# A change to a kernel

A Trainium2 kernel in raw Bass. Each change is traced through the code before it is run; then its result is given, and at the end why.

## The inputs

From the reference program:

~~~python
kernel_name = 'mk_decoder_postln_d2_seqx_r4_4818c7'
~~~

The reference program's inputs, by name, type and shape:

~~~text
x: float32 [32, 128, 256]
ctx_1024: float32 [32, 128, 256]
L0_attn_Wg: float32 [256, 256]
L0_attn_bg: float32 [256]
L0_attn_Wv: float32 [256, 256]
L0_attn_bv: float32 [256]
L0_attn_Wo: float32 [256, 256]
L0_attn_bo: float32 [256]
L0_xattn_Wq: float32 [256, 256]
L0_xattn_bq: float32 [256]
L0_xattn_Wk: float32 [256, 256]
L0_xattn_bk: float32 [256]
L0_xattn_Wv: float32 [256, 256]
L0_xattn_bv: float32 [256]
L0_xattn_Wo: float32 [256, 256]
L0_xattn_bo: float32 [256]
L0_ffn_w_int8: int32 [256, 256]
L0_ffn_weight_scale: float32 []
L0_ffn_bias: float32 [256]
L1_attn_ln_w: float32 [256]
L1_attn_ln_b: float32 [256]
L1_attn_v_w: float32 [512, 256]
L1_attn_v_b: float32 [512]
L1_attn_mx_w: float32 [1152, 256]
L1_attn_mx_b: float32 [1152]
L1_attn_h_w: float32 [256, 512]
L1_attn_h_b: float32 [256]
L1_attn_qk_gamma: float32 [2, 128]
L1_attn_qk_beta: float32 [2, 128]
L1_attn_ema_delta: float32 [256, 16, 1]
L1_attn_ema_alpha: float32 [256, 16, 1]
L1_attn_ema_beta: float32 [256, 16, 1]
L1_attn_ema_gamma: float32 [256, 16]
L1_attn_ema_omega: float32 [256]
L1_attn_rb_alpha: float32 [1, 128]
L1_attn_rb_beta: float32 [1, 128]
L1_xattn_Wq: float32 [1024, 256]
L1_xattn_bq: float32 [1024]
L1_xattn_Wk: float32 [1024, 256]
L1_xattn_bk: float32 [1024]
L1_xattn_Wv: float32 [1024, 256]
L1_xattn_bv: float32 [1024]
L1_xattn_Wo: float32 [256, 1024]
L1_xattn_bo: float32 [256]
L1_ffn_router_w: float32 [8, 256]
L1_ffn_w1: float32 [8, 256, 1024]
L1_ffn_w2: float32 [8, 1024, 256]
~~~

## The kernel

This version passes the check below. Parts that the changes do not touch are left out, as marked.

~~~python
import math
from contextlib import ExitStack
import numpy as np
import concourse.bass as bass
from concourse import mybir
F32 = mybir.dt.float32
BF16 = mybir.dt.bfloat16
I32 = mybir.dt.int32
U32 = mybir.dt.uint32
ALU = mybir.AluOpType
ACT = mybir.ActivationFunctionType
AX = mybir.AxisListType
P = 128
B, S, D = 32, 128, 256
TILES = B * S // P
H = 16
HALF = H // 2
HD = D // H
LN_EPS = 1e-5
def pipeline(eng, rounds, unroll, steps, depth=2):
# ... lines 21 to 35 left out
def item_done(eng, sem, n, inc=1):
    eng.wait_ge(sem, (n + 1) * inc)
def slot_free(eng, sem, n, depth, inc=1):
    if type(n) is int and n < depth:
        return
    eng.wait_ge(sem, (n + (1 - depth)) * inc)
class Kit:
    def __init__(self, nc, stack, name):
        self.nc, self.stack, self.name, self.sems = nc, stack, name, []
    def sb(self, name, shape, dt=F32):
        return self.stack.enter_context(self.nc.sbuf_tensor(f"{self.name}_{name}", shape, dt))
    def ps(self, name, shape, dt=F32):
        return self.stack.enter_context(self.nc.psum_tensor(f"{self.name}_{name}", shape, dt))
    def sem(self, name):
        handle = self.stack.enter_context(self.nc.semaphore(f"{self.name}_{name}"))
        self.sems.append(handle.num)
        return handle
# ... lines 53 to 58 left out
            def _(sp):
                for first, last in zip(firsts, lasts):
                    sp.sem_clear(range(first, last + 1))
# ... lines 62 to 69 left out
def identity_f32(nc, pool, t, made):
    pool.memset(t[:, :], 0.0).then_inc(made, 1)
    pool.wait_ge(made, 1)
    pool.affine_select(out=t[:, :], in_=t[:, :], compare_op=ALU.not_equal, fill=1.0, base=0,
                       pattern=[[-1, P]], channel_multiplier=1).then_inc(made, 1)
def l0_attn(nc, x_in, wgv, bgv, att_out):
    with ExitStack() as stack:
        kit = Kit(nc, stack, "l0a")
# ... lines 78 to 82 left out
        ident = kit.sb("ident", [P, P])
# ... lines 84 to 87 left out
        kit = Kit(nc, stack, "l0ap")
# ... lines 89 to 91 left out
        xt = kit.sb("xt", [P, 2, D])
# ... lines 93 to 95 left out
        ps_t = [kit.ps(f"ps_t{u}", [P, D]) for u in range(2)]
        ps_gv = [kit.ps(f"ps_gv{u}", [P, 2 * D]) for u in range(2)]
        w_loaded, b_loaded, made = kit.sem("w_loaded"), kit.sem("b_loaded"), kit.sem("ident_made")
        x_loaded = [kit.sem(f"x_loaded{u}") for u in range(2)]
        xt_ready, xt_copied, gv_ready = kit.sem("xt_ready"), kit.sem("xt_copied"), kit.sem("gv_ready")
# ... lines 101 to 108 left out
                def load(k, u):
                    slot_free(sp, xt_ready, 2 * k + u, 2)
                    sp.dma_start(x[:, u, :], x_in[2 * k + u, :, :]).then_inc(x_loaded[u], 16)
# ... lines 112 to 135 left out
                def copy_xt(k, u):
                    n = 2 * k + u
                    item_done(act, xt_ready, n)
                    slot_free(act, gv_ready, n, 2)
                    act.activation(xt[:, u, :], ps_t[u][:, :], ACT.Copy).then_inc(xt_copied, 1)
# ... lines 141 to 180 left out
        kit = Kit(nc, stack, "l0ah")
# ... lines 182 to 364 left out
                def store(k, u):
                    item_done(sp, normalised, 2 * k + u)
                    sp.dma_start(att_out[k, :, u * P:(u + 1) * P], o[:, u, :, :].rearrange("p h d -> p (h d)")).then_inc(o_stored[u], 16)
# ... lines 368 to 373 left out
        self.stats = kit.sb("ln_stats", [P, 2, 6])
        self.mv = kit.sb("ln_mv", [P, 2, 2])
        self.ve = kit.sb("ln_ve", [P, 2, 1])
        self.rstd = kit.sb("ln_rstd", [P, 2, 1])
        self.half = kit.sb("ln_half", [P, 1])
        self.spare = kit.sb("ln_spare", [P, 1])
        self.eps = kit.sb("ln_eps", [P, 1])
        self.half_set = kit.sem("ln_half_set")
        self.stats_done, self.mv_done = kit.sem("ln_stats_done"), kit.sem("ln_mv_done")
        self.ve_done, self.rstd_done = kit.sem("ln_ve_done"), kit.sem("ln_rstd_done")
    def preset(self, pool):
        pool.memset(self.half[:, :], -0.5).then_inc(self.half_set, 1)
        pool.memset(self.eps[:, :], LN_EPS).then_inc(self.half_set, 1)
        pool.wait_ge(self.half_set, 2)
# ... lines 388 to 400 left out
    def apply(self, dve, out, r, n, u, normed):
        item_done(dve, self.rstd_done, n)
        dve.tensor_scalar(out, r, self.mv[:, u, 0:1], self.rstd[:, u, :], ALU.subtract, ALU.mult).then_inc(normed, 1)
# ... lines 404 to 407 left out
        kit = Kit(nc, stack, name)
        ident = kit.sb("ident", [P, P])
# ... lines 410 to 412 left out
        at = kit.sb("at", [P, 2, feats])
# ... lines 414 to 417 left out
        ps_t = [kit.ps(f"ps_t{u}", [P, feats]) for u in range(2)]
        ps_y = [kit.ps(f"ps_y{u}", [P, D]) for u in range(2)]
        w_loaded, b_loaded, made = kit.sem("w_loaded"), kit.sem("b_loaded"), kit.sem("ident_made")
        a_loaded = [kit.sem(f"a_loaded{u}") for u in range(2)]
        x_loaded = [kit.sem(f"x_loaded{u}") for u in range(2)]
        stored = [kit.sem(f"stored{u}") for u in range(2)]
        transposed, at_copied, projected = kit.sem("transposed"), kit.sem("at_copied"), kit.sem("projected")
        x_biased, residual_done, normed = kit.sem("x_biased"), kit.sem("residual_done"), kit.sem("normed")
        norm = NormSteps(kit)
# ... lines 427 to 466 left out
                def store(k, u):
                    n = 2 * k + u
                    item_done(act, normed, n)
                    act.dma_start(x_out[n, :, :], y[:, u, :]).then_inc(stored[u], 16)
# ... lines 471 to 483 left out
                def root(k, u):
                    norm.root(pool, 2 * k + u, u, normed)
# ... lines 486 to 496 left out
                def apply(k, u):
                    n = 2 * k + u
                    slot_free(dve, stored[u], k, 1, 16)
                    norm.apply(dve, y[:, u, :], r[:, u, :], n, u, normed)
# ... lines 501 to 504 left out
        kit = Kit(nc, stack, "l0x")
        ident = kit.sb("ident", [P, P])
# ... lines 507 to 522 left out
        ps_t = kit.ps("ps_t", [P, 4, P])
# ... lines 524 to 556 left out
                def load(k, b):
                    for c, src in enumerate((x_in, ctx)):
                        slot_free(sp, xct_ready, k, 2)
                        sp.dma_start(xc[:, b, c, :], src[k, :, :]).then_inc(xc_loaded[c][b], 16)
                def store(n, k, b, u):
                    item_done(sp, normalised, n)
                    sp.dma_start(att_out[k, :, u * P:(u + 1) * P],
                                 o[:, u, :, :].rearrange("p h d -> p (h d)")).then_inc(o_stored[u], 16)
# ... lines 565 to 690 left out
def l0_ffn(nc, x_in, w_int, w_scale, bias_row, x_out):
    magic = 1.5 * 2.0 ** 23
    with ExitStack() as stack:
        kit = Kit(nc, stack, "ffn")
        ident = kit.sb("ident", [P, P])
# ... lines 696 to 705 left out
        half = kit.sb("half", [P, 1])
        xs = kit.sb("xs", [P, 2, D])
# ... lines 708 to 711 left out
        ps_t = [kit.ps(f"ps_t{u}", [P, D], BF16) for u in range(2)]
        ps_y = [kit.ps(f"ps_y{u}", [P, D]) for u in range(2)]
# ... lines 714 to 719 left out
        x_loaded = [kit.sem(f"x_loaded{u}") for u in range(2)]
        stored = [kit.sem(f"stored{u}") for u in range(2)]
        norm = NormSteps(kit)
        with nc.Block() as block:
# ... lines 724 to 752 left out
                def root(k, u):
                    norm.root(pool, 2 * k + u, u, normed)
# ... lines 755 to 772 left out
                def store(k, u):
                    n = 2 * k + u
                    item_done(act, normed, n)
                    act.dma_start(x_out[n, :, :], y[:, u, :]).then_inc(stored[u], 16)
# ... lines 777 to 799 left out
            def _(dve):
# ... lines 801 to 836 left out
                def apply(k, u):
                    n = 2 * k + u
                    slot_free(dve, stored[u], k, 1, 16)
                    norm.apply(dve, y[:, u, :], r[:, u, :], n, u, normed)
                pipeline(dve, TILES // 2, 2, [(0, statistics), (2, residual), (0, quantise), (3, apply)])
        kit.clear_semaphores()
L, BM, Z, HV, NE = B, S, 128, 512, 16
BQ = P // L
def mega_norm(nc, x_in, ln_w, ln_b, xn_out):
    with ExitStack() as stack:
        kit = Kit(nc, stack, "mn")
# ... lines 848 to 852 left out
        wb_loaded, normed, scaled, shifted = (kit.sem(n) for n in ("wb_loaded", "normed", "scaled", "shifted"))
        x_loaded = [kit.sem(f"x_loaded{u}") for u in range(2)]
        stored = [kit.sem(f"stored{u}") for u in range(2)]
        norm = NormSteps(kit)
        with nc.Block() as block:
            @block.sync
            def _(sp):
                sp.dma_start(wb[:, 0, :], bcast(ln_w)).then_inc(wb_loaded, 16)
                sp.dma_start(wb[:, 1, :], bcast(ln_b)).then_inc(wb_loaded, 16)
                def load(k, u):
                    n = 2 * k + u
                    slot_free(sp, normed, n, 2)
                    sp.dma_start(x[:, u, :], x_in[n, :, :]).then_inc(x_loaded[u], 16)
                pipeline(sp, TILES // 2, 2, [(0, load)])
            @block.vector
            def _(dve):
                def statistics(k, u):
                    n = 2 * k + u
                    item_done(dve, x_loaded[u], k, 16)
                    norm.statistics(dve, x[:, u, :], n, u, normed)
                def apply(k, u):
                    n = 2 * k + u
                    slot_free(dve, scaled, n, 2)
                    norm.apply(dve, xh[:, u, :], x[:, u, :], n, u, normed)
                pipeline(dve, TILES // 2, 2, [(0, statistics), (1, apply)])
            @block.gpsimd
            def _(pool):
                norm.preset(pool)
                pool.wait_ge(wb_loaded, 32)
                def root(k, u):
                    norm.root(pool, 2 * k + u, u, normed)
# ... lines 884 to 893 left out
            def _(act):
                def store(k, u):
                    n = 2 * k + u
                    item_done(act, shifted, n)
                    act.dma_start(xn_out[n, :, :], y[:, u, :]).then_inc(stored[u], 16)
# ... lines 899 to 902 left out
def mega_conv(nc, xn, ema, gamma, omega, toep, mx_out):
    G, CH = 4, D // 4
    with ExitStack() as stack:
        kit = Kit(nc, stack, "mc")
# ... lines 907 to 912 left out
        lag = kit.sb("lag", [P, L])
# ... lines 914 to 919 left out
        xg = kit.sb("xg", [P, BM, CH])
        o = kit.sb("o", [P, BM, CH])
        ps = [kit.ps(f"ps{i}", [P, 4, BM]) for i in range(2)]
# ... lines 923 to 928 left out
        with nc.Block() as block:
# ... lines 930 to 951 left out
            def _(pool):
                pool.iota(lag[:, :], pattern=[[1, L]], base=0, channel_multiplier=0,
                          allow_small_or_imprecise_dtypes=True).then_inc(lag_set, 1)
                pool.memset(kp[:, :, 0:L - 1], 0.0).then_inc(pad_zeroed, 1)
                pool.memset(t[:, :, :], 0.0).then_inc(t_zeroed, 1)
# ... lines 957 to 1007 left out
def mega_attn(nc, x_in, xn_in, mx_in, m, x_out):
    with ExitStack() as stack:
        kit = Kit(nc, stack, "ma")
        ident = kit.sb("ident", [P, P])
# ... lines 1012 to 1029 left out
        xt = kit.sb("xt", [P, 2, 4, P])
# ... lines 1031 to 1041 left out
        ps_t = kit.ps("ps_t", [P, 4, P])
# ... lines 1043 to 1045 left out
        ps_h = kit.ps("ps_h", [P, HV])
# ... lines 1047 to 1060 left out
        x_loaded = [kit.sem(f"x_loaded{u}") for u in range(2)]
        stored = [kit.sem(f"stored{u}") for u in range(2)]
        norm = NormSteps(kit)
# ... lines 1064 to 1067 left out
        with nc.Block() as block:
            @block.sync
            def _(sp):
# ... lines 1071 to 1078 left out
                def load(k, u):
                    n = 2 * k + u
                    for c, src in enumerate((xn_in, mx_in)):
                        slot_free(sp, xt_ready, n, 2)
                        sp.dma_start(xin[:, u, c, :], tiles(src)[n, :, :, :]).then_inc(xin_loaded[c][u], 16)
                def load_x(k, u):
                    n = 2 * k + u
                    slot_free(sp, diff_done, n, 2)
                    slot_free(sp, x_doubled, n, 2)
                    sp.dma_start(x[:, u, :], tiles(x_in)[n, :, :, :]).then_inc(x_loaded[u], 16)
                def store(k, u):
                    n = 2 * k + u
                    item_done(sp, normed, n)
                    sp.dma_start(tiles(x_out)[n, :, :, :], y[:, u, :]).then_inc(stored[u], 16)
# ... lines 1093 to 1096 left out
            def _(pool):
# ... lines 1098 to 1109 left out
                def root(k, u):
                    norm.root(pool, 2 * k + u, u, normed)
                pipeline(pool, TILES // 2, 2, [(1, add_hb), (2, double_x), (2, root)])
            @block.scalar
            def _(act):
                def copy_xt(k, u):
# ... lines 1116 to 1145 left out
                def copy_et(k, u):
# ... lines 1147 to 1149 left out
                    act.activation(et[:, u, :], ps_e[:, :], ACT.Copy).then_inc(et_copied, 1)
# ... lines 1151 to 1158 left out
            def _(dve):
                dve.wait_ge(w_loaded, 13 * 16)
# ... lines 1161 to 1192 left out
                def gate(k, u):
# ... lines 1194 to 1216 left out
                def softmax_max(k, u):
# ... lines 1218 to 1222 left out
                    dve.tensor_reduce(st[:, u, 0:1], s[:, u, :], AX.X, ALU.max, negate=True).then_inc(maxed, 1)
# ... lines 1224 to 1236 left out
                def mix(k, u):
# ... lines 1238 to 1245 left out
                    dve.scalar_tensor_tensor(out=gx[:, u, :], in0=h2[:, u, :], scalar=0.5, in1=x[:, u, :],
                                             op0=ALU.mult, op1=ALU.subtract).then_inc(diff_done, 1)
# ... lines 1248 to 1259 left out
                def apply(k, u):
                    n = 2 * k + u
                    slot_free(dve, stored[u], k, 1, 16)
                    norm.apply(dve, y[:, u, :], r[:, u, :], n, u, normed)
# ... lines 1264 to 1266 left out
            def _(pe):
                pe.wait_ge(made, 2)
# ... lines 1269 to 1271 left out
                pe.wait_ge(w_loaded, 13 * 16)
# ... lines 1273 to 1280 left out
                def attend(k, u):
# ... lines 1282 to 1285 left out
                    pe.matmul(ps_h[:, :], et[:, u, :], v2[:, u, :], start=True, stop=True).then_inc(attended, 1)
# ... lines 1287 to 1298 left out
                def transpose_e(k, u):
# ... lines 1300 to 1302 left out
                    pe.transpose(ps_e[:, :], e[:, u, :], ident[:, :]).then_inc(e_transposed, 1)
# ... lines 1304 to 1323 left out
def l1_xattn(nc, x_in, ctx, w, att_out):
# ... lines 1325 to 1331 left out
    with ExitStack() as stack:
        kit = Kit(nc, stack, "l1x")
        ident = kit.sb("ident", [P, P])
# ... lines 1335 to 1347 left out
        ps_t = kit.ps("ps_t", [P, 4, P])
# ... lines 1349 to 1362 left out
        with nc.Block() as block:
            @block.gpsimd
            def _(pool):
                identity_f32(nc, pool, ident, made)
            @block.sync
            def _(sp):
# ... lines 1369 to 1373 left out
                def load(t, b):
                    for c, src in enumerate((x_in, ctx)):
                        slot_free(sp, xct_ready, t, 2)
                        sp.dma_start(xc[:, b, c, :], src[t, :, :]).then_inc(xc_loaded[c][b], 16)
                def store(n, t, b, j, s):
                    item_done(sp, normalised, n)
                    sp.dma_start(att_out[t, :, QF * j:QF * j + QF],
                                 o[:, s, :, :].rearrange("p h d -> p (h d)")).then_inc(o_stored[s], 16)
# ... lines 1382 to 1385 left out
            def _(pe):
                pe.wait_ge(made, 2)
# ... lines 1388 to 1424 left out
                def apply(n, t, b, j, s):
# ... lines 1426 to 1436 left out
            def _(act):
                def copy_xct(t, b):
                    item_done(act, xct_ready, t)
                    slot_free(act, v_projected, UNITS * t + UNITS - 1, 2 * UNITS)
                    act.activation(xct[:, b, :, :].rearrange("p a n -> p (a n)"),
                                   ps_t[:, :, :].rearrange("p a n -> p (a n)"), ACT.Copy).then_inc(xct_copied, 1)
# ... lines 1443 to 1446 left out
                def copy_et(n, t, b, j, s):
                    item_done(act, e_transposed, n)
                    slot_free(act, applied, n, 2)
                    act.activation(et[:, s, :, :], ps_e[:, :, :], ACT.Copy).then_inc(et_copied, 1)
                pipeline(act, rounds, 2 * UNITS, [(3, per_unit8(copy_et)), (0, per_tile8(copy_xct)), (2, per_unit8(exponentials))])
            @block.vector
            def _(dve):
                dve.memset(va[:, :, :, W:W + 1], 1.0).then_inc(ones_set, 1)
                dve.wait_ge(weights_loaded, 5 * 16)
                def add_bias(n, t, b, j, s):
                    item_done(dve, qk_projected, n)
                    slot_free(dve, scored, n, 2)
                    dve.tensor_tensor(qkt[:, s, :, :, :], ps_qk[s][:, :, :, :],
                                      b_qk[:, j, :, :].unsqueeze(3).to_broadcast([P, 2, 2, P]), ALU.add).then_inc(qk_biased, 1)
# ... lines 1461 to 1464 left out
                def shift(n, t, b, j, s):
                    item_done(dve, scored, n)
                    dve.tensor_reduce(st[:, s, 0, :], ps_s[:, :, 0:2, :], AX.X, ALU.max).then_inc(maxed, 1)
                    item_done(dve, maxed, n)
                    slot_free(dve, exped, n, 2)
                    dve.tensor_tensor(sx[:, s, :, :].rearrange("p (r g) j -> p r g j", g=2), ps_s[:, :, 0:2, :],
                                      st[:, s, 0, :].rearrange("p (r g) -> p r g", g=2).unsqueeze(3).to_broadcast([P, 2, 2, P]),
                                      ALU.subtract).then_inc(shifted, 1)
# ... lines 1473 to 1477 left out
                    slot_free(dve, o_stored[s], n // 2, 1, 16)
                    dve.tensor_tensor(o[:, s, :, :], po[:, :, 0:W], spread(st[:, s, 1, :], W), ALU.mult).then_inc(normalised, 1)
                pipeline(dve, rounds, 2 * UNITS, [(2, per_unit8(shift)), (1, per_unit8(add_bias)), (3, per_unit8(normalise))])
# ... lines 1481 to 1495 stand in the diff
        ident = kit.sb("ident", [P, P])
# ... lines 1497 to 1506 stand in the diff
        top = kit.sb("top", [P, 2, TILES])
        pick = kit.sb("pick", [P, TILES])
        gk = kit.sb("gk", [P, 5, TILES])
# ... lines 1510 to 1525 stand in the diff
                identity_f32(nc, pool, ident, made)
                pool.memset(ones[:, :], 1.0).then_inc(preset, 1)
# ... lines 1528 to 1590 stand in the diff
                    count[0] += 1
                    dve.wait_ge(step, count[0])
                def over_experts(a):
                    return a.unsqueeze(2).to_broadcast([P, TILES, EXPERTS])
# ... lines 1595 to 1612 left out
                then(dve.tensor_copy(run[0][:, :, :, :], ps_c[:, :, :, :]))
                shift, a = 1, 0
                while shift < TILES:
                    then(dve.tensor_copy(run[1 - a][:, :, 0:shift, :], run[a][:, :, 0:shift, :]))
# ... lines 1617 to 1731 stand in the diff
    attention_output(nc, "l0ao", att0, t["wo0"], t["bo0"], t["x"], x1)
    att1 = nc.dram_tensor("att1", (TILES, P, D), F32, kind="Internal").ap()
    l0_xattn(nc, x1, t["ctx"], t["xwq"], t["xwk"], t["xwv"], t["xbq"], t["xbk"], t["xbv"], att1)
    attention_output(nc, "l0xo", att1, t["xwo"], t["xbo"], x1, x2)
    l0_ffn(nc, x2, t["fw"], t["fs"], t["fb"], x3)
    xn, mx = (nc.dram_tensor(n, (L, BM, D), F32, kind="Internal").ap() for n in ("xn", "mx"))
    toep = nc.dram_tensor("toep", (L, D, L), F32, kind="Internal").ap()
    mega_norm(nc, x3, t["mlnw"], t["mlnb"], xn)
    mega_conv(nc, xn, t["ema"], t["emag"], t["emao"], toep, mx)
    mega_attn(nc, x3, xn, mx, {k[1:]: v for k, v in t.items() if k[0] == "m"}, x4)
# ... lines 1742 to 1748 stand in the diff
    def a(name):
        return np.asarray(inputs[name])
    def padded(w):
        wide = np.zeros(w.shape[:-1] + (H, 32), w.dtype)
        wide[..., :HD] = w.reshape(w.shape[:-1] + (H, HD))
# ... lines 1754 to 1766 left out
    half = Z // 2
# ... lines 1768 to 1771 left out
    arrays |= {
# ... lines 1773 to 1779 left out
        "mzp": np.concatenate([mb[None, D:D + Z], a("L1_attn_qk_gamma"), a("L1_attn_qk_beta")]).T,
        "mrot": rot.astype(np.float32), "msame": same.astype(np.float32),
        "mab": np.stack([ab, np.roll(ab, half, axis=1)], axis=1).transpose(2, 0, 1),
    }
    bqk = np.stack([a("L1_xattn_bq"), a("L1_xattn_bk")]).reshape(2, 4, 2, P)
# ... lines 1785 to 1791 stand in the diff
    t = {k: nc.dram_tensor(f"in_{k}", v.shape, mybir.dt.from_np(v.dtype), kind="ExternalInput").ap()
         for k, v in arrays.items()}
    out = nc.dram_tensor("out_0", (B, S, D), F32, kind="ExternalOutput").ap()
# ... lines 1795 to 1797 left out
~~~

## The check

Each version is built for the chip and then run in the instruction-level simulator with its race detector on. The run must end, and the outputs must be finite and agree with the reference within bounds. A version can fail by a data race, a semaphore race, a deadlock, NaN or inf, wrong values, a read of memory that it has not written, or a refusal by the build. The simulator fills memory that was never written with NaN and refuses most reads of bytes that still belong to an earlier tile. The race detector takes semaphore waits and drains, with what follows from them, as order. Queue order serves between TensorE's matmuls and transposes, except in the row-tile case below; on another engine it does not order a compute instruction's write after an earlier compute instruction's read, whatever the distance. It also counts as data races, when nothing orders them, two engines on one PSUM bank and 32-partition quadrant, reads included; two matmuls from different row tiles of one tiling mode into one bank and quadrant; and two Pool instructions in which different Q7 cores both read or both write the same 16 partitions, the cores being counted from each operand's start partition. A wait on an engine's compute instruction covers its earlier compute instructions. Most reads of SBUF or PSUM bytes last written under another tensor's name are refused, padding included.

## Change 1, to the kernel above

~~~diff
--- before.py
+++ after.py
@@ -1481,15 +1481,17 @@
         kit.clear_semaphores()
 EXPERTS, FFN, TOPK = 8, 1024, 2
 CAPACITY = max(1, int(1.25 * (B * S) / EXPERTS * TOPK))
-def l1_moe(nc, x_in, router, w1, w2, x_out):
+def l1_moe(nc, x_in, router, w12, xs, xs_zeroed, x_out):
+    ys = nc.dram_tensor("ys", (SLOTS, D), F32, kind="Internal").ap()
     with ExitStack() as stack:
         kit = Kit(nc, stack, "moe")
         acc = kit.sb("acc", [P, TILES, D])
-        xt = kit.sb("xt", [P, 2, TILES, P])
-        gate = kit.sb("gate", [P, EXPERTS, TILES])
-        moe_route(nc, x_in, router, acc, xt, gate)
-        moe_experts(nc, w1, w2, acc, xt, gate, x_out)
-def moe_route(nc, x_in, router, acc, xt, gate):
+        gate = kit.sb("gate", [P, TOPK, TILES])
+        slot = kit.sb("slot", [P, TOPK, TILES], U32)
+        expert = kit.sb("expert", [P, GROUPS], I32)
+        moe_route(nc, x_in, router, acc, gate, slot, expert)
+        moe_experts(nc, w12, acc, gate, slot, expert, xs, xs_zeroed, ys, x_out)
+def moe_route(nc, x_in, router, acc, gate, slot, expert):
     N = TILES * EXPERTS
     with ExitStack() as stack:
         kit = Kit(nc, stack, "mr")
@@ -1497,10 +1499,21 @@
         ones = kit.sb("ones", [P, P])
         upto = kit.sb("upto", [P, P])
         rw = kit.sb("rw", [P, 2, EXPERTS])
-        xcur = kit.sb("xcur", [P, 2, D])
         xtc = kit.sb("xtc", [P, 2, D])
         lg = kit.sb("lg", [P, TILES, EXPERTS])
         prio = kit.sb("prio", [P, EXPERTS])
+        before = kit.sb("before", [P, EXPERTS, EXPERTS])
+        levels = kit.sb("levels", [P, EXPERTS, MAX_GROUPS])
+        over = kit.sb("over", [P, EXPERTS, MAX_GROUPS])
+        index = kit.sb("index", [P, GROUPS, EXPERTS])
+        ended = kit.sb("ended", [P, GROUPS, EXPERTS])
+        at = kit.sb("at", [P, GROUPS])
+        cnt = kit.sb("cnt", [P, EXPERTS])
+        grp = kit.sb("grp", [P, EXPERTS])
+        sums = kit.sb("sums", [P, EXPERTS, EXPERTS])
+        first = kit.sb("first", [P, EXPERTS])
+        end = kit.sb("end", [P, EXPERTS])
+        base = kit.sb("base", [P, 2, EXPERTS])
         big = kit.sb("big", [P, 2, TILES, EXPERTS])
         eq = kit.sb("eq", [P, TILES, EXPERTS])
         hot = kit.sb("hot", [P, 2, TILES, EXPERTS])
@@ -1510,16 +1523,18 @@
         run = [kit.sb(f"run{i}", [P, 2, TILES, EXPERTS]) for i in range(2)]
         pos = kit.sb("pos", [P, 2, TILES, EXPERTS])
         gg = kit.sb("gg", [P, 2, TILES, EXPERTS])
+        kept = kit.sb("kept", [P, 2, TILES])
+        sf = kit.sb("sf", [P, 2, TILES])
         ps_t = [kit.ps(f"ps_t{u}", [P, 2, P]) for u in range(2)]
         ps_l = [kit.ps(f"ps_l{u}", [P, 512]) for u in range(2)]
         ps_w = kit.ps("ps_w", [P, 2, TILES, EXPERTS])
         ps_c = kit.ps("ps_c", [P, 2, TILES, EXPERTS])
-        names = ("made", "preset", "cut", "w_loaded", "transposed", "xt_copied", "xt_kept", "routed", "lg_copied",
+        names = ("made", "preset", "cut", "w_loaded", "transposed", "xt_copied", "routed", "lg_copied",
                  "step", "exped", "counted")
-        (made, preset, cut, w_loaded, transposed, xt_copied, xt_kept, routed, lg_copied,
+        (made, preset, cut, w_loaded, transposed, xt_copied, routed, lg_copied,
          step, exped, counted) = (kit.sem(n) for n in names)
-        x_loaded = [kit.sem(f"x_loaded{u}") for u in range(2)]
-        acc_loaded = kit.sem("acc_loaded")
+        LOAD = 4
+        x_loaded = [kit.sem(f"x_loaded{i}") for i in range(TILES // LOAD)]
         with nc.Block() as block:
             @block.gpsimd
             def _(pool):
@@ -1528,63 +1543,63 @@
                 pool.memset(upto[:, :], 1.0).then_inc(preset, 1)
                 pool.iota(prio[:, :], pattern=[[-1, EXPERTS]], base=EXPERTS, channel_multiplier=0,
                           allow_small_or_imprecise_dtypes=True).then_inc(preset, 1)
-                pool.wait_ge(preset, 3)
+                pool.memset(before[:, :, :], 1.0).then_inc(preset, 1)
+                pool.iota(levels[:, :, :], pattern=[[0, EXPERTS], [GROUP, MAX_GROUPS]], base=0, channel_multiplier=0,
+                          allow_small_or_imprecise_dtypes=True).then_inc(preset, 1)
+                pool.iota(index[:, :, :], pattern=[[1, GROUPS], [0, EXPERTS]], base=0, channel_multiplier=0,
+                          allow_small_or_imprecise_dtypes=True).then_inc(preset, 1)
+                pool.wait_ge(preset, 6)
                 pool.affine_select(out=upto[:, :], in_=upto[:, :], compare_op=ALU.is_ge, fill=0.0, base=0,
                                    pattern=[[1, P]], channel_multiplier=-1).then_inc(cut, 1)
+                pool.affine_select(out=before[:, :, :], in_=before[:, :, :], compare_op=ALU.is_gt, fill=0.0, base=0,
+                                   pattern=[[1, EXPERTS], [-1, EXPERTS]], channel_multiplier=0).then_inc(cut, 1)
             @block.sync
             def _(sp):
                 sp.dma_start(rw[:, :, :], router.rearrange("(k p) n -> p k n", p=P)).then_inc(w_loaded, 16)
-                sp.dma_start(acc[:, :, :], x_in.rearrange("t p d -> p t d")).then_inc(acc_loaded, 16)
-                def load(k, u):
-                    n = 2 * k + u
-                    slot_free(sp, transposed, n, 2)
-                    sp.dma_start(xcur[:, u, :], x_in[n, :, :]).then_inc(x_loaded[u], 16)
-                pipeline(sp, TILES // 2, 2, [(0, load)])
-                sp.wait_ge(acc_loaded, 16)
+                for i in range(TILES // LOAD):
+                    sp.dma_start(acc[:, LOAD * i:LOAD * i + LOAD, :],
+                                 x_in[LOAD * i:LOAD * i + LOAD, :, :].rearrange("t p d -> p t d")).then_inc(x_loaded[i], 16)
             @block.tensor
             def _(pe):
                 pe.wait_ge(made, 2)
                 pe.wait_ge(w_loaded, 16)
-                def transposes(k, u):
-                    n = 2 * k + u
-                    item_done(pe, x_loaded[u], k, 16)
-                    slot_free(pe, xt_kept, n, 2)
+                def transposes(n):
+                    pe.wait_ge(x_loaded[n // LOAD], 16)
+                    slot_free(pe, xt_copied, n, 2)
                     for c in range(2):
-                        last = pe.transpose(ps_t[u][:, c, :], xcur[:, u, c * P:(c + 1) * P], ident[:, :])
+                        last = pe.transpose(ps_t[n % 2][:, c, :], acc[:, n, c * P:(c + 1) * P], ident[:, :])
                     last.then_inc(transposed, 1)
-                def logits(k, u):
-                    n = 2 * k + u
+                def logits(n):
                     item_done(pe, xt_copied, n)
                     slot_free(pe, lg_copied, n, 2)
                     for c in range(2):
-                        last = pe.matmul(ps_l[u][:, 0:EXPERTS], xtc[:, u, c * P:(c + 1) * P], rw[:, c, :], start=c == 0, stop=c == 1)
+                        last = pe.matmul(ps_l[n % 2][:, 0:EXPERTS], xtc[:, n % 2, c * P:(c + 1) * P], rw[:, c, :],
+                                         start=c == 0, stop=c == 1)
                     last.then_inc(routed, 1)
-                pipeline(pe, TILES // 2, 2, [(0, transposes), (1, logits)])
-                pe.wait_ge(cut, 1)
+                unrolled(TILES, [(0, transposes), (1, logits)])
+                pe.wait_ge(cut, 2)
                 pe.wait_ge(step, ONE_HOTS_DONE)
                 flat = hot[:, :, :, :].rearrange("p k t e -> p (k t e)")
                 pe.matmul(ps_w[:, :, :, :].rearrange("p k t e -> p (k t e)"), upto[:, :], flat, start=True, stop=True)
                 pe.matmul(ps_c[:, :, :, :].rearrange("p k t e -> p (k t e)"), ones[:, :], flat, start=True, stop=True).then_inc(counted, 1)
             @block.scalar
             def _(act):
-                def copy_xt(k, u):
-                    n = 2 * k + u
+                def copy_xt(n):
                     item_done(act, transposed, n)
                     slot_free(act, routed, n, 2)
-                    act.activation(xtc[:, u, :], ps_t[u][:, :, :].rearrange("p c t -> p (c t)"), ACT.Copy).then_inc(xt_copied, 1)
-                    act.activation(xt[:, :, n, :], ps_t[u][:, :, :], ACT.Copy).then_inc(xt_kept, 1)
-                pipeline(act, TILES // 2, 2, [(0, copy_xt)])
+                    act.activation(xtc[:, n % 2, :], ps_t[n % 2][:, :, :].rearrange("p c t -> p (c t)"), ACT.Copy).then_inc(xt_copied, 1)
+                unrolled(TILES, [(0, copy_xt)])
                 act.wait_ge(step, DIFF_DONE)
                 act.activation(gk[:, 1, :], gk[:, 0, :], ACT.Exp).then_inc(exped, 1)
             @block.vector
             def _(dve):
-                def copy_logits(k, u):
-                    n = 2 * k + u
+                def copy_logits(n):
                     item_done(dve, routed, n)
-                    dve.tensor_scalar(lg[:, n, :], ps_l[u][:, 0:EXPERTS], 1.0, None, ALU.mult).then_inc(lg_copied, 1)
-                pipeline(dve, TILES // 2, 2, [(0, copy_logits)])
+                    dve.tensor_scalar(lg[:, n, :], ps_l[n % 2][:, 0:EXPERTS], 1.0, None, ALU.mult).then_inc(lg_copied, 1)
+                unrolled(TILES, [(0, copy_logits)])
                 dve.wait_ge(lg_copied, TILES)
-                dve.wait_ge(preset, 3)
+                dve.wait_ge(preset, 6)
+                dve.wait_ge(cut, 2)
                 count = [0]
                 def then(ins):
                     ins.then_inc(step, 1)
@@ -1617,115 +1632,213 @@
                     then(dve.tensor_tensor(run[1 - a][:, :, shift:, :], run[a][:, :, shift:, :],
                                            run[a][:, :, 0:TILES - shift, :], ALU.add))
                     shift, a = 2 * shift, 1 - a
+                total = run[a][:, :, TILES - 1, :]
+                then(dve.tensor_tensor(cnt[:, :], total[:, 0, :], total[:, 1, :], ALU.add))
+                then(dve.tensor_tensor(over[:, :, :], cnt[:, :].unsqueeze(2).to_broadcast([P, EXPERTS, MAX_GROUPS]),
+                                       levels[:, :, :], ALU.is_gt))
+                then(dve.tensor_reduce(grp[:, :], over[:, :, :], AX.X, ALU.add))
+                then(dve.tensor_tensor(sums[:, :, :], grp[:, :].unsqueeze(1).to_broadcast([P, EXPERTS, EXPERTS]),
+                                       before[:, :, :], ALU.mult))
+                then(dve.tensor_reduce(first[:, :], sums[:, :, :], AX.X, ALU.add))
+                then(dve.tensor_tensor(end[:, :], first[:, :], grp[:, :], ALU.add))
+                then(dve.tensor_tensor(ended[:, :, :], index[:, :, :],
+                                       end[:, :].unsqueeze(1).to_broadcast([P, GROUPS, EXPERTS]), ALU.is_ge))
+                then(dve.tensor_reduce(at[:, :], ended[:, :, :], AX.X, ALU.add))
+                then(dve.tensor_scalar(expert[:, :], at[:, :], float(EXPERTS - 1), None, ALU.min))
                 then(dve.tensor_copy(pos[:, :, 0:1, :], ps_w[:, :, 0:1, :]))
                 then(dve.tensor_tensor(pos[:, :, 1:, :], ps_w[:, :, 1:, :], run[a][:, :, 0:TILES - 1, :], ALU.add))
                 then(dve.scalar_tensor_tensor(out=gg[:, :, :, :], in0=pos[:, :, :, :], scalar=float(CAPACITY), in1=hot[:, :, :, :],
                                               op0=ALU.is_le, op1=ALU.mult))
+                then(dve.tensor_reduce(kept[:, :, :], gg[:, :, :, :], AX.X, ALU.add))
+                then(dve.tensor_tensor(gate[:, :, :], kept[:, :, :], gk[:, 3:5, :], ALU.mult))
+                then(dve.tensor_scalar(base[:, 0, :], first[:, :], float(GROUP), -1.0, ALU.mult, ALU.add))
+                then(dve.tensor_tensor(base[:, 1, :], base[:, 0, :], total[:, 0, :], ALU.add))
                 for c in range(2):
-                    then(dve.tensor_tensor(pos[:, c, :, :], gg[:, c, :, :], over_experts(gk[:, 3 + c, :]), ALU.mult))
-                then(dve.tensor_tensor(gate[:, :, :].rearrange("p e t -> p t e"), pos[:, 0, :, :], pos[:, 1, :, :], ALU.add))
+                    then(dve.tensor_tensor(gg[:, c, :, :], pos[:, c, :, :], base[:, c, :].unsqueeze(1).to_broadcast([P, TILES, EXPERTS]), ALU.add))
+                then(dve.tensor_tensor(pos[:, :, :, :], gg[:, :, :, :], hot[:, :, :, :], ALU.mult))
+                then(dve.tensor_reduce(sf[:, :, :], pos[:, :, :, :], AX.X, ALU.add))
+                then(dve.tensor_copy(slot[:, :, :], sf[:, :, :]))
         kit.clear_semaphores()
 ONE_HOTS_DONE = 11
 DIFF_DONE = 12
-def moe_experts(nc, w1, w2, acc, xt, gate, x_out):
-    CT = 4
-    CHUNKS, FC = TILES // CT, FFN // P
+def moe_experts(nc, w12, acc, gate, slot, expert, xs, xs_zeroed, ys, x_out):
+    FC, Q, WB, HB, YB = FFN // P, GROUP // P, 3, 4, 4
+    W2 = 2 * FFN
     with ExitStack() as stack:
         kit = Kit(nc, stack, "me")
-        w1s = kit.sb("w1s", [P, 2, FFN])
-        w2s = kit.sb("w2s", [P, FC, D])
-        h = kit.sb("h", [P, 2, FC, CT * P])
-        y = kit.sb("y", [P, 2, D])
-        carrier = kit.sb("carrier", [P, 1])
-        ps_h = [kit.ps(f"ps_h{i}", [P, CT * P]) for i in range(4)]
-        ps_y = [kit.ps(f"ps_y{i}", [P, D]) for i in range(4)]
-        names = ("w1_loaded", "w2_loaded", "hidden", "gelued", "down", "added", "normed")
-        w1_loaded, w2_loaded, hidden, gelued, down, added, normed = (kit.sem(n) for n in names)
-        stored = [kit.sem(f"stored{u}") for u in range(2)]
-        norm = NormSteps(kit)
-        def item(f):
-            return lambda e, c: f(CHUNKS * e + c, e, c)
+        ident = kit.sb("ident", [P, P])
+        w = kit.sb("w", [P, WB, W2 + FC * D])
+        xg = kit.sb("xg", [P, 3, Q, D])
+        xt = kit.sb("xt", [P, 2, 2, GROUP])
+        h = kit.sb("h", [P, 2, FC, GROUP])
+        yo = kit.sb("yo", [P, 2, Q, D])
+        yg = kit.sb("yg", [P, 2 * YB, TOPK, D])
+        r1 = kit.sb("r1", [P, 2, D])
+        stats = kit.sb("stats", [P, TILES, 6])
+        mv = kit.sb("mv", [P, TILES, 2])
+        ve = kit.sb("ve", [P, TILES])
+        rstd = kit.sb("rstd", [P, TILES])
+        half = kit.sb("half", [P, YB])
+        eps = kit.sb("eps", [P, YB])
+        out = kit.sb("out", [P, YB, D])
+        ps_t = [kit.ps(f"ps_t{i}", [P, 2, GROUP]) for i in range(2)]
+        ps_h = [kit.ps(f"ps_h{i}", [P, 2, GROUP]) for i in range(HB)]
+        ps_y = [kit.ps(f"ps_y{i}", [P, 2 * D]) for i in range(Q)]
+        names = ("made", "half_set", "dispatched", "transposed", "xt_copied", "hidden", "gelued", "down", "y_copied",
+                 "first_added", "both_added", "stats_done", "mv_done", "ve_done", "rstd_done", "normed")
+        (made, half_set, dispatched, transposed, xt_copied, hidden, gelued, down, y_copied,
+         first_added, both_added, stats_done, mv_done, ve_done, rstd_done, normed) = (kit.sem(n) for n in names)
+        w_loaded = [kit.sem(f"w_loaded{i}") for i in range(WB)]
+        xg_loaded = [kit.sem(f"xg_loaded{i}") for i in range(3)]
+        yo_stored = [kit.sem(f"yo_stored{i}") for i in range(2)]
+        gathered = [kit.sem(f"gathered{i}") for i in range(2 * YB)]
+        stored = [kit.sem(f"stored{i}") for i in range(YB)]
         with nc.Block() as block:
+            @block.gpsimd
+            def _(pool):
+                pool.wait_ge(xs_zeroed, 16)
+                for t in range(TILES):
+                    for k in range(TOPK):
+                        pool.indirect_dma_start(xs, bass.IndirectOffsetOnAxis(slot[:, k, t:t + 1], 0),
+                                                acc[:, t, :], None).then_inc(dispatched, 16)
+                identity_f32(nc, pool, ident, made)
+                pool.memset(half[:, :], -0.5).then_inc(half_set, 1)
+                pool.memset(eps[:, :], LN_EPS).then_inc(half_set, 1)
+                pool.wait_ge(half_set, 2)
+                for i in range(2):
+                    pool.wait_ge(yo_stored[i], 16 * ((GROUPS + 1 - i) // 2))
+                def gather(b):
+                    for t in range(YB * b, YB * b + YB):
+                        slot_free(pool, both_added, t, 2 * YB)
+                        for k in range(TOPK):
+                            pool.indirect_dma_start(yg[:, t % (2 * YB), k, :], None, ys,
+                                                    bass.IndirectOffsetOnAxis(slot[:, k, t:t + 1], 0)).then_inc(gathered[t % (2 * YB)], 16)
+                def root(b):
+                    at = slice(YB * b, YB * b + YB)
+                    pool.wait_ge(mv_done, YB * (b + 1))
+                    pool.tensor_tensor(ve[:, at], mv[:, at, 1], eps[:, :], ALU.add).then_inc(ve_done, 1)
+                    pool.wait_ge(ve_done, b + 1)
+                    pool.tensor_tensor(rstd[:, at], ve[:, at], half[:, :], ALU.pow).then_inc(rstd_done, 1)
+                unrolled(TILES // YB, [(0, gather), (1, root)])
             @block.sync
             def _(sp):
-                def load(e, c):
-                    if c:
-                        return
-                    slot_free(sp, hidden, e, 1, CHUNKS * FC)
-                    sp.dma_start(w1s[:, :, :], w1[e, :, :].rearrange("(k p) f -> p k f", p=P)).then_inc(w1_loaded, 16)
-                    slot_free(sp, down, e, 1, CHUNKS * CT)
-                    sp.dma_start(w2s[:, :, :], w2[e, :, :].rearrange("(k p) d -> p k d", p=P)).then_inc(w2_loaded, 16)
-                pipeline(sp, EXPERTS, CHUNKS, [(0, load)])
-                def store(k, u):
-                    item_done(sp, normed, 2 * k + u)
-                    sp.dma_start(x_out[2 * k + u, :, :], y[:, u, :]).then_inc(stored[u], 16)
-                pipeline(sp, TILES // 2, 2, [(0, store)])
-                for u in range(2):
-                    sp.wait_ge(stored[u], 16 * TILES // 2)
+                def load_w(j):
+                    slot_free(sp, down, j, WB, Q)
+                    e = sp.value_load(expert[0:1, j:j + 1], min_val=0, max_val=EXPERTS - 1)
+                    sp.dma_start(w[:, j % WB, :], w12[bass.ds(e, 1), :, :].rearrange("e p n -> (e p) n")).then_inc(w_loaded[j % WB], 16)
+                def load_x(j):
+                    if j == 0:
+                        sp.wait_ge(dispatched, 16 * TOPK * TILES)
+                    slot_free(sp, transposed, j, 3)
+                    sp.dma_start(xg[:, j % 3, :, :], xs[GROUP * j:GROUP * j + GROUP, :].rearrange("(q p) d -> p q d", p=P)
+                                 ).then_inc(xg_loaded[j % 3], 16)
+                def store_y(j):
+                    item_done(sp, y_copied, j, Q)
+                    sp.dma_start(ys[GROUP * j:GROUP * j + GROUP, :].rearrange("(q p) d -> p q d", p=P),
+                                 yo[:, j % 2, :, :]).then_inc(yo_stored[j % 2], 16)
+                unrolled(GROUPS, [(0, load_w), (0, load_x), (3, store_y)])
+                def store(t):
+                    item_done(sp, normed, t)
+                    sp.dma_start(x_out[t, :, :], out[:, t % YB, :]).then_inc(stored[t % YB], 16)
+                unrolled(TILES, [(0, store)])
+                for i in range(YB):
+                    sp.wait_ge(stored[i], 16 * TILES // YB)
             @block.tensor
             def _(pe):
-                def up(n, e, c):
-                    if c == 0:
-                        item_done(pe, w1_loaded, e, 16)
-                    for f in range(FC):
-                        if f < 4:
-                            slot_free(pe, gelued, FC * n + f, 4) if type(n) is int else pe.wait_ge(gelued, FC * n + f - 3)
-                        else:
-                            pe.wait_ge(gelued, FC * n + f - 3)
-                        for kk in range(2):
-                            last = pe.matmul(ps_h[f % 4][:, :], w1s[:, kk, f * P:(f + 1) * P],
-                                             xt[:, kk, CT * c:CT * c + CT, :], start=kk == 0, stop=kk == 1)
+                pe.wait_ge(made, 2)
+                def transposes(j):
+                    item_done(pe, xg_loaded[j % 3], j // 3, 16)
+                    slot_free(pe, xt_copied, j, 2)
+                    for q in range(Q):
+                        for c in range(2):
+                            last = pe.transpose(ps_t[j % 2][:, c, q * P:(q + 1) * P], xg[:, j % 3, q, c * P:(c + 1) * P], ident[:, :])
+                    last.then_inc(transposed, 1)
+                def up(j):
+                    item_done(pe, w_loaded[j % WB], j // WB, 16)
+                    item_done(pe, xt_copied, j)
+                    for i in range(FC // 2):
+                        slot_free(pe, gelued, FC // 2 * j + i, HB)
+                        for f in (2 * i, 2 * i + 1):
+                            for c in range(2):
+                                last = pe.matmul(ps_h[i % HB][:, f % 2, :], w[:, j % WB, FFN * c + f * P:FFN * c + f * P + P],
+                                                 xt[:, j % 2, c, :], start=c == 0, stop=c == 1)
                         last.then_inc(hidden, 1)
-                def down_(n, e, c):
-                    if c == 0:
-                        item_done(pe, w2_loaded, e, 16)
-                    pe.wait_ge(gelued, FC * n + FC)
-                    for q in range(CT):
-                        slot_free(pe, added, CT * n + q, 4)
+                def down_(j):
+                    pe.wait_ge(gelued, FC // 2 * (j + 1))
+                    for q in range(Q):
+                        slot_free(pe, y_copied, Q * j + q, Q)
                         for f in range(FC):
-                            last = pe.matmul(ps_y[q][:, :], h[:, c % 2, f, q * P:(q + 1) * P], w2s[:, f, :],
-                                             start=f == 0, stop=f == FC - 1)
+                            last = pe.matmul(ps_y[q][:, 0:D], h[:, j % 2, f, q * P:(q + 1) * P],
+                                             w[:, j % WB, W2 + D * f:W2 + D * f + D], start=f == 0, stop=f == FC - 1)
                         last.then_inc(down, 1)
-                pipeline(pe, EXPERTS, CHUNKS, [(0, item(up)), (1, item(down_))])
+                unrolled(GROUPS, [(0, transposes), (1, up), (2, down_)])
             @block.scalar
             def _(act):
-                def gelu(n, e, c):
-                    slot_free(act, down, CT * n + CT - 1, 2 * CT)
-                    for f in range(FC):
-                        act.wait_ge(hidden, FC * n + f + 1)
-                        act.activation(h[:, c % 2, f, :], ps_h[f % 4][:, :], ACT.Gelu).then_inc(gelued, 1)
-                pipeline(act, EXPERTS, CHUNKS, [(0, item(gelu))])
+                def gelu(j):
+                    slot_free(act, down, j, 2, Q)
+                    for i in range(FC // 2):
+                        item_done(act, hidden, FC // 2 * j + i)
+                        act.activation(h[:, j % 2, 2 * i:2 * i + 2, :], ps_h[i % HB][:, :, :], ACT.Gelu).then_inc(gelued, 1)
+                unrolled(GROUPS, [(0, gelu)])
             @block.vector
             def _(dve):
-                def add(e, t, q):
-                    dve.wait_ge(down, TILES * e + t + 1)
-                    slot_free(dve, added, TILES * e + t, TILES)
-                    dve.scalar_tensor_tensor(out=acc[:, t, :], in0=ps_y[q][:, :], scalar=gate[:, e, bass.ds(t, 1)],
-                                             in1=acc[:, t, :], op0=ALU.mult, op1=ALU.add).then_inc(added, 1)
-                def accumulate(e, c):
-                    for q in range(CT):
-                        add(e, CT * c + q, q)
-                pipeline(dve, EXPERTS - 1, CHUNKS, [(0, accumulate)])
-                def add_last(c, q):
-                    add(EXPERTS - 1, CT * c + q, q)
-                def statistics(c, q):
-                    t = CT * c + q
-                    dve.wait_ge(added, TILES * (EXPERTS - 1) + t + 1)
-                    if type(t) is not int:
-                        dve.memset(carrier[:, :], 0.0)
-                    norm.statistics(dve, acc[:, t, :], t, q % 2, normed)
-                def apply(c, q):
-                    slot_free(dve, stored[q % 2], 2 * c + q // 2, 1, 16)
-                    norm.apply(dve, y[:, q % 2, :], acc[:, CT * c + q, :], CT * c + q, q % 2, normed)
-                pipeline(dve, TILES // CT, CT, [(0, add_last), (1, statistics), (2, apply)], depth=6)
-            @block.gpsimd
-            def _(pool):
-                norm.preset(pool)
-                def root(k, u):
-                    norm.root(pool, 2 * k + u, u, normed)
-                pipeline(pool, TILES // 2, 2, [(0, root)])
+                def copy_xt(j):
+                    item_done(dve, transposed, j)
+                    slot_free(dve, hidden, j, 2, FC // 2)
+                    dve.tensor_copy(xt[:, j % 2, :, :], ps_t[j % 2][:, :, :]).then_inc(xt_copied, 1)
+                def copy_y(j):
+                    slot_free(dve, yo_stored[j % 2], j // 2, 1, 16)
+                    for q in range(Q):
+                        item_done(dve, down, Q * j + q)
+                        dve.tensor_copy(yo[:, j % 2, q, :], ps_y[q][:, 0:D]).then_inc(y_copied, 1)
+                unrolled(GROUPS, [(0, copy_xt), (2, copy_y)])
+                def combine(t):
+                    item_done(dve, gathered[t % (2 * YB)], t // (2 * YB), 16 * TOPK)
+                    slot_free(dve, both_added, t, 2)
+                    dve.scalar_tensor_tensor(out=r1[:, t % 2, :], in0=yg[:, t % (2 * YB), 0, :], scalar=gate[:, 0, t:t + 1],
+                                             in1=acc[:, t, :], op0=ALU.mult, op1=ALU.add).then_inc(first_added, 1)
+                    item_done(dve, first_added, t)
+                    dve.scalar_tensor_tensor(out=acc[:, t, :], in0=yg[:, t % (2 * YB), 1, :], scalar=gate[:, 1, t:t + 1],
+                                             in1=r1[:, t % 2, :], op0=ALU.mult, op1=ALU.add).then_inc(both_added, 1)
+                    item_done(dve, both_added, t)
+                    dve.bn_stats(stats[:, t, :], acc[:, t, :]).then_inc(stats_done, 1)
+                    item_done(dve, stats_done, t)
+                    dve.bn_aggr(mv[:, t, :], stats[:, t, :]).then_inc(mv_done, 1)
+                def apply(t):
+                    item_done(dve, rstd_done, t // YB)
+                    slot_free(dve, stored[t % YB], t // YB, 1, 16)
+                    dve.tensor_scalar(out[:, t % YB, :], acc[:, t, :], mv[:, t, 0:1], rstd[:, t:t + 1],
+                                      ALU.subtract, ALU.mult).then_inc(normed, 1)
+                unrolled(TILES, [(0, combine), (YB, apply)])
         kit.clear_semaphores()
+def unrolled(count, steps):
+    for s in range(count + max(lag for lag, _ in steps)):
+        for lag, f in steps:
+            if 0 <= s - lag < count:
+                f(s - lag)
+GROUP = 256
+GROUPS = (TOPK * B * S - EXPERTS) // GROUP + EXPERTS
+MAX_GROUPS = B * S // GROUP
+SLOTS = GROUPS * GROUP
+def zero_rows(nc, kit, xs):
+    zero = kit.sb("zero", [P, D])
+    zero_set, zeroed = kit.sem("zero_set"), kit.sem("zeroed")
+    with nc.Block() as block:
+        @block.vector
+        def _(dve):
+            dve.memset(zero[:, :], 0.0).then_inc(zero_set, 1)
+        @block.sync
+        def _(sp):
+            sp.wait_ge(zero_set, 1)
+            sp.dma_start(xs.rearrange("(p n) d -> p n d", p=P),
+                         zero[:, :].unsqueeze(1).to_broadcast([P, SLOTS // P, D])).then_inc(zeroed, 16)
+    return zeroed
 def decoder(nc, t, out):
+    with ExitStack() as stack:
+        decoder_stages(nc, t, out, Kit(nc, stack, "dec"))
+def decoder_stages(nc, t, out, kit):
+    xs = nc.dram_tensor("xs", (SLOTS, D), F32, kind="Internal").ap()
+    xs_zeroed = zero_rows(nc, kit, xs)
     x1, x2, x3, x4, x5 = (nc.dram_tensor(f"x{n}", (TILES, P, D), F32, kind="Internal").ap() for n in range(1, 6))
     att0 = nc.dram_tensor("att0", (TILES, P, D), F32, kind="Internal").ap()
     l0_attn(nc, t["x"], t["wgv"], t["bgv"], att0)
@@ -1742,7 +1855,7 @@
     att2 = nc.dram_tensor("att2", (TILES, P, 4 * D), F32, kind="Internal").ap()
     l1_xattn(nc, x4, t["ctx"], {k[1:]: v for k, v in t.items() if k[0] == "y"}, att2)
     attention_output(nc, "l1xo", att2, t["ywo"], t["ybo"], x4, x5)
-    l1_moe(nc, x5, t["router"], t["w1"], t["w2"], out)
+    l1_moe(nc, x5, t["router"], t["w12"], xs, xs_zeroed, out)
 def kernel(**inputs):
     import concourse.bacc as bacc
     from concourse.bass_utils import run_bass_kernel_spmd
@@ -1785,7 +1898,9 @@
     arrays |= {
         "ywq": a("L1_xattn_Wq").T, "ywk": a("L1_xattn_Wk").T, "ywv": a("L1_xattn_Wv").T, "ywo": a("L1_xattn_Wo").T,
         "ybqk": bqk.transpose(3, 1, 0, 2), "ybv": a("L1_xattn_bv"), "ybo": a("L1_xattn_bo"),
-        "router": a("L1_ffn_router_w").T, "w1": a("L1_ffn_w1"), "w2": a("L1_ffn_w2"),
+        "router": a("L1_ffn_router_w").T,
+        "w12": np.concatenate([a("L1_ffn_w1").reshape(EXPERTS, 2, P, FFN).transpose(0, 2, 1, 3).reshape(EXPERTS, P, 2 * FFN),
+                               a("L1_ffn_w2").reshape(EXPERTS, FFN // P, P, D).transpose(0, 2, 1, 3).reshape(EXPERTS, P, FFN // P * D)], axis=2),
     }
     arrays = {k: np.ascontiguousarray(v) for k, v in arrays.items()}
     nc = bacc.Bacc("TRN2", target_bir_lowering=False, num_devices=1)
~~~

### Trace

1. The hunks, in order.
- `l1_moe`: new DRAM `ys`; `gate` becomes [P,2,32]; `slot` (U32) and `expert` (I32) are added; `xt` goes.
- `moe_route` tensors: scratch is added for group counts; `xcur`, `xt_kept` and `acc_loaded` go; there are eight `x_loaded` semaphores.
- `moe_route` engines: `preset` goes to 6 and `cut` to 2; transposes read `acc`; loops are unrolled; the DVE chain gets a slot computation.
- `moe_experts`: rewritten as scatter to `xs`, 39 groups of 256 rows, store to `ys`, gather, combine, norm.
- `zero_rows`, `unrolled` and the constants; `decoder` holds a kit for the whole program; the host packs `w12`.

2. Constants. GROUPS = (8192-8)//256 + 8 = 39. Can the experts need more? The sum of ceil(c/256) is at most floor((8192+8*255)/256) = 39. MAX_GROUPS = 16, and one expert gets at most 4096 rows if a token's two picks differ; levels 0..3840 with `is_gt` then give ceil. SLOTS = 9984, and 9984/128 = 78 is whole.

3. Route presets. The `preset` increments are ones, upto, prio, before, levels, index: 6, which Pool and DVE both await. `cut` gets two; PE and DVE wait for 2. `before[e,e']` keeps 1 where e-e' > 0, so `first` is the exclusive sum of `grp`. The name tuple has 11 entries on both sides.

4. Route loops. `transposes(n)` waits `x_loaded[n // LOAD]` at 16, one DMA per semaphore, so partial counts cannot mix. At n=2 it waits `xt_copied` >= 1, the only remaining reader of `ps_t[0]`. At n=31 it waits for 30. `logits` is one step behind, and `copy_xt` waits `routed` >= n-1, so `xtc` has no overwrite. `acc` is only read here. All eight loads are awaited by PE before the semaphores are cleared.

5. Slot arithmetic. `ONE_HOTS_DONE` and `DIFF_DONE` count steps that precede the insertions, so 11 and 12 stand. Every `then` waits its own increment, which orders each DVE write before the next read. Position is 1-based within choice k; `base[0]` = 256*first-1, and `base[1]` adds choice 0's total. The slots of both choices are therefore disjoint and begin at 256*first. Is `gg` overwritten too early? `kept` reads it and is awaited before `gg[:, c]` is rewritten. Dropped tokens still get a slot; their gate is 0. Values below 9984 convert exactly to U32. `expert` is the count of ends <= group, clamped to 7.

6. The zeroed rows. `zero_set` orders the memset before the DMA; `zero` belongs to the outer stack, so its bytes are not reused while the DMA runs. Pool does `pool.wait_ge(xs_zeroed, 16)` before scattering, so padding rows are finite and initialised. The tensor costs 1 KiB in every stage; most stage allocations are left out, so that total cannot be formed.

7. Scatter. 64 indirect DMAs add 16 each to `dispatched`; SP waits 16*2*32 = 1024, the full total, so every one has landed. Do two scatters overlap? By step 5 all rows named are distinct, so neither a repeated index in a DMA nor a clash between DMAs arises at the real addresses. Whether the detector uses those addresses rather than the whole of `xs` is not on the printed lines. `slot` was finished in the prior kit's block.

8. PSUM and SBUF of `moe_experts`. `ps_t` 2, `ps_h` 4, `ps_y` 2, each 2 KiB: exactly 8 banks. SBUF: acc 32, w 48, h 16, yg 16, xg 6, xt 4, yo 4, out 4, r1 2 KiB and small items: about 134 KiB, below 208. In `ps_h` the second f starts after the first pair has finished accumulating; `first_mm` clears bits, not data, as the Trainium skill's PSUM page says, so the first half survives.

9. Group pipeline on SP and PE, j=0, 5, 38. SP step 5: `load_w(5)` waits `down` >= 6, that is `down_(2)`, on PE step 4; `load_x(5)` waits `transposed` >= 3; `store_y(2)` waits `y_copied` >= 6. PE step 4 needs `xg` of 4 and `w` of 3, both loaded earlier, and `down_(2)` needs `y_copied` >= 3 and 4, from `copy_y(1)`, which needs no store wait. At j=38 `load_w` waits `down` >= 72, `down_(35)`, whose `copy_y(34)` needs the store of 32, issued at SP step 35. No cycle.

10. ACT and DVE in the groups. `gelu(j)` waits `down` >= 2(j-1), so `h[j%2]` is free; that is PE step j, before `up(j)` at step j+1. `up` waits `gelued` >= 4j+i-3 for its bank, and `hidden` rises once per i, four per group. `copy_xt(j)` waits `hidden` >= 4(j-1), so `up(j-2)` is done with `xt`. DVE step j does `copy_xt(j)` then `copy_y(j-2)`; PE step j does the matching transposes and down. `ps_y[q]` is rewritten after `y_copied` >= 2j+q-1, exactly its previous reader. Each buffer is a full bank, so no collision.

11. Dynamic weight. `value_load(expert[0:1, j:j+1])` reads an I32 from the preceding block, bounded 0..7. `w12[ds(e,1)]` merges e of size 1 with p at matching strides into [128,4096], equal to `w[:, j % WB, :]`. The host layout puts w1 row c*128+p at FFN*c and w2 row f*128+p at 2048+256f, as the matmuls index it.

12. Gather. Pool waits `yo_stored` at 16*20 and 16*19, matching 20 even and 19 odd groups, so every row of `ys` is written. Does combine overwrite `acc` while a scatter reads it? Combine waits a gather, which follows the stores, which follow `dispatched` = 1024: ordered.
`gathered[t%8]` gets 32 per use, and t+8 is issued only after `both_added` >= t+1, so no mixing.

13. Norm tail. `gather(2)` waits up to `both_added` 4; tiles 4..7 come from `gather(1)`. `apply(0)` at DVE step 4 needs `root(0)`, issued in Pool step 1, before `gather(2)`. `gather(3)` needs tile 7, whose step includes `apply(3)`, again `root(0)`. No cycle through b=7. `r1` is guarded at distance 2; stats, mv, ve and rstd are each awaited. `out` waits `stored[t%4]` >= 16*(t//4); SP ends at 128 each, 8 stores by 16.

14. Forecast. No fault closes in the printed lines. The riskiest new access is the read of `xs` after the scatters, closed by `sp.wait_ge(dispatched, 16 * TOPK * TILES)`, with `xs_zeroed` covering padding. Residual risk lies in how overlapping indirect destinations are judged, and in the extra 1 KiB in unseen stages. A pass is expected.

Verdict before the run: it passes the check (chance of passing: 80 in 100).

### Result

The version passed the check. It also gave the right result on a Trainium2 chip.

## Why change 1 passed

A near version produced NaN or inf:

~~~text
NonfiniteError: xs has 52480 nan elements, 80.078125%
~~~

From that version to this one:

~~~diff
--- before.py
+++ after.py
@@ -1482,6 +1482,5 @@
 EXPERTS, FFN, TOPK = 8, 1024, 2
 CAPACITY = max(1, int(1.25 * (B * S) / EXPERTS * TOPK))
-def l1_moe(nc, x_in, router, w12, x_out):
-    xs = nc.dram_tensor("xs", (SLOTS, D), F32, kind="Internal").ap()
+def l1_moe(nc, x_in, router, w12, xs, xs_zeroed, x_out):
     ys = nc.dram_tensor("ys", (SLOTS, D), F32, kind="Internal").ap()
     with ExitStack() as stack:
@@ -1492,5 +1491,5 @@
         expert = kit.sb("expert", [P, GROUPS], I32)
         moe_route(nc, x_in, router, acc, gate, slot, expert)
-        moe_experts(nc, w12, acc, gate, slot, expert, xs, ys, x_out)
+        moe_experts(nc, w12, acc, gate, slot, expert, xs, xs_zeroed, ys, x_out)
 def moe_route(nc, x_in, router, acc, gate, slot, expert):
     N = TILES * EXPERTS
@@ -1663,5 +1662,5 @@
 ONE_HOTS_DONE = 11
 DIFF_DONE = 12
-def moe_experts(nc, w12, acc, gate, slot, expert, xs, ys, x_out):
+def moe_experts(nc, w12, acc, gate, slot, expert, xs, xs_zeroed, ys, x_out):
     FC, Q, WB, HB, YB = FFN // P, GROUP // P, 3, 4, 4
     W2 = 2 * FFN
@@ -1698,4 +1697,5 @@
             @block.gpsimd
             def _(pool):
+                pool.wait_ge(xs_zeroed, 16)
                 for t in range(TILES):
                     for k in range(TOPK):
@@ -1821,5 +1821,23 @@
 MAX_GROUPS = B * S // GROUP
 SLOTS = GROUPS * GROUP
+def zero_rows(nc, kit, xs):
+    zero = kit.sb("zero", [P, D])
+    zero_set, zeroed = kit.sem("zero_set"), kit.sem("zeroed")
+    with nc.Block() as block:
+        @block.vector
+        def _(dve):
+            dve.memset(zero[:, :], 0.0).then_inc(zero_set, 1)
+        @block.sync
+        def _(sp):
+            sp.wait_ge(zero_set, 1)
+            sp.dma_start(xs.rearrange("(p n) d -> p n d", p=P),
+                         zero[:, :].unsqueeze(1).to_broadcast([P, SLOTS // P, D])).then_inc(zeroed, 16)
+    return zeroed
 def decoder(nc, t, out):
+    with ExitStack() as stack:
+        decoder_stages(nc, t, out, Kit(nc, stack, "dec"))
+def decoder_stages(nc, t, out, kit):
+    xs = nc.dram_tensor("xs", (SLOTS, D), F32, kind="Internal").ap()
+    xs_zeroed = zero_rows(nc, kit, xs)
     x1, x2, x3, x4, x5 = (nc.dram_tensor(f"x{n}", (TILES, P, D), F32, kind="Internal").ap() for n in range(1, 6))
     att0 = nc.dram_tensor("att0", (TILES, P, D), F32, kind="Internal").ap()
@@ -1838,5 +1856,5 @@
     l1_xattn(nc, x4, t["ctx"], {k[1:]: v for k, v in t.items() if k[0] == "y"}, att2)
     attention_output(nc, "l1xo", att2, t["ywo"], t["ybo"], x4, x5)
-    l1_moe(nc, x5, t["router"], t["w12"], out)
+    l1_moe(nc, x5, t["router"], t["w12"], xs, xs_zeroed, out)
 def kernel(**inputs):
     import concourse.bacc as bacc
~~~

The easiest place to break is the padding of `xs`. Experts fill whole 256-row groups, but the scatter writes only 8192 of the 9984 rows, and `load_x` reads every group in full.

The near version has no `zero_rows`, and its scatter does not wait on `xs_zeroed`. Its message gives 52480 NaN elements as 80.078125%, so the access held 65536 elements. That is 256 rows of 256 columns, exactly one `load_x` group: 205 rows unwritten and 51 filled. The message does not name the DMA; the size makes `load_x` the likely one.

The passing version writes all 78*128 rows in `zero_rows`. `pool.wait_ge(xs_zeroed, 16)` lets the scatter start only after the zeros land, so late zeros cannot overwrite tokens. The Trainium skill's DMA page says that only the full completion count shows the data has landed. `sp.wait_ge(dispatched, 16 * TOPK * TILES)` then holds the first group read until 64 scatters have added 1024.

The deciding rule comes from the check: memory never written holds NaN, and non-finite data met on the way fails.

The trace in hindsight. Step 6 decided the forecast, naming the padding rows and `xs_zeroed`, the fault shown by the near run; steps 7 and 12 closed the order of scatter, read and overwrite of `acc`. The pass settles two doubts for the checker: the 64 scatters into `xs` are not reported as races, and the extra 1 KiB fits in every stage. The chip run gave the right result too. In step 5, that 11 and 12 still stand rested partly on left-out lines of the DVE chain.

To carry over. When a kernel begins to scatter rows into a padded buffer and read it back in whole groups, check who writes the rows no token claims, and that the scatter waits for that fill to complete.
